# A change to a kernel

A Trainium2 kernel in raw Bass. Each change is traced through the code before it is run; then its result is given, and at the end why.

## The inputs

From the reference program:

~~~python
kernel_name = 'mk_macaron_d1_jaxref_r8_38d75e'
_drawn_inputs = setup_inputs
def setup_inputs(seed: int=0):
    np.random.seed(seed)
    _w = jnp.asarray
    def _L0_attn_setup():
        import jax, jax.numpy as jnp
        import numpy as np
        D_MODEL = 128
        Q_HEADS = 16
        KV_HEADS = 4
        HEAD_DIM = D_MODEL // Q_HEADS
        KV_DIM = HEAD_DIM * KV_HEADS
        GROUPS = Q_HEADS // KV_HEADS
        LN_EPS = 1e-05
        NEG_INF = -10000000000.0
        key = jax.random.key(seed)
        ks = jax.random.split(key, 6)
        b, n = (2, 256)
        def xavier(k, fan_in, fan_out):
            limit = np.sqrt(6.0 / (fan_in + fan_out)).astype(np.float32)
            return jax.random.uniform(k, (fan_in, fan_out), jnp.float32, -limit, limit)
        return {'x': jax.random.normal(ks[0], (b, n, D_MODEL), jnp.float32), 'Wq': xavier(ks[1], D_MODEL, D_MODEL), 'bq': jnp.zeros((D_MODEL,), jnp.float32), 'Wk': xavier(ks[2], D_MODEL, KV_DIM), 'bk': jnp.zeros((KV_DIM,), jnp.float32), 'Wv': xavier(ks[3], D_MODEL, KV_DIM), 'bv': jnp.zeros((KV_DIM,), jnp.float32), 'ln_g': jnp.ones((D_MODEL,), jnp.float32), 'ln_b': jnp.zeros((D_MODEL,), jnp.float32), 'Wo': xavier(ks[4], D_MODEL, D_MODEL), 'bo': jnp.zeros((D_MODEL,), jnp.float32)}
    _L0_attn_in = _L0_attn_setup()
    def _L0_ffn_setup():
        import jax, jax.numpy as jnp
        import numpy as np
        DIM = 128
        HIDDEN = 384
        SCALE = 1.0 / 127.0
        def _dequant(w_int, dtype):
            return w_int.astype(dtype) * jnp.asarray(SCALE, dtype)
        key = jax.random.key(seed)
        k_x, k_g, k_u, k_d = jax.random.split(key, 4)
        x = jax.random.normal(k_x, (4, 256, DIM), dtype=jnp.float32)
        w_gate = jax.random.randint(k_g, (HIDDEN, DIM), -127, 128, dtype=jnp.int32)
        w_up = jax.random.randint(k_u, (HIDDEN, DIM), -127, 128, dtype=jnp.int32)
        w_down = jax.random.randint(k_d, (DIM, HIDDEN), -127, 128, dtype=jnp.int32)
        return {'x': x, 'w_gate': w_gate, 'w_up': w_up, 'w_down': w_down}
    _L0_ffn_in = _L0_ffn_setup()
    _d = {'L0_attn_x': _L0_attn_in['x'], 'L0_attn_Wq': _L0_attn_in['Wq'], 'L0_attn_bq': _L0_attn_in['bq'], 'L0_attn_Wk': _L0_attn_in['Wk'], 'L0_attn_bk': _L0_attn_in['bk'], 'L0_attn_Wv': _L0_attn_in['Wv'], 'L0_attn_bv': _L0_attn_in['bv'], 'L0_attn_ln_g': _L0_attn_in['ln_g'], 'L0_attn_ln_b': _L0_attn_in['ln_b'], 'L0_attn_Wo': _L0_attn_in['Wo'], 'L0_attn_bo': _L0_attn_in['bo'], 'L0_ffn_w_gate': _L0_ffn_in['w_gate'], 'L0_ffn_w_up': _L0_ffn_in['w_up'], 'L0_ffn_w_down': _L0_ffn_in['w_down']}
    _x0 = _d['L0_attn_x']
    _d['L0_attn_x'] = jax.random.normal(jax.random.fold_in(jax.random.key(seed), 1), (8, 512, 128), dtype=_x0.dtype)
    del _x0
    return _d
def setup_inputs(seed=0):
    import zlib
    import numpy as np
    out = dict(_drawn_inputs(seed))
    spreads = {'L0_attn_bq': (0.0, 0.8),
     'L0_attn_bk': (0.0, 0.8),
     'L0_attn_bv': (0.0, 0.8),
     'L0_attn_ln_g': (1.0, 0.6),
     'L0_attn_ln_b': (0.0, 0.8),
     'L0_attn_bo': (0.0, 0.8)}
    factors = {'L0_attn_Wq': 8.0, 'L0_attn_Wk': 8.0, 'L0_attn_Wv': 8.0, 'L0_attn_Wo': 7.215}
    for name, (base, spread) in spreads.items():
        noise = np.random.default_rng([zlib.crc32(name.encode()), seed]).standard_normal(out[name].shape)
        drawn = base * np.exp(spread * noise) if base else spread * noise
        out[name] = jnp.asarray(drawn.astype(out[name].dtype))
    for name, factor in factors.items():
        out[name] = (out[name] * factor).astype(out[name].dtype)
    return out
~~~

## The kernel

This version passes the check below.

~~~python
from contextlib import ExitStack
import numpy as np
import concourse.bass as bass
from concourse import mybir
F32 = mybir.dt.float32
F16 = mybir.dt.float16
BF16 = mybir.dt.bfloat16
I32 = mybir.dt.int32
ALU = mybir.AluOpType
ACT = mybir.ActivationFunctionType
AX = mybir.AxisListType
P = 128
ENTRIES, TOKENS, D = 8, 512, 128
TILES = TOKENS // P
G, H, HD = 4, 4, 8
KB = 32
BLOCKS = TOKENS // KB
CHUNKS = 3
HIDDEN = CHUNKS * P
EPS = 1e-5
WSCALE = 2.0 ** -7
QSCALE = float(HD) ** -0.5
TANH_SCALE = 0.5 * 128.0 / 127.0
FFN_SCALE = 0.25 * (128.0 / 127.0) ** 3
MASKED = -1e30
PROBS_RING = 8
ADDED = 9
PACK = {}
_at = 0
for _name, _n in (("wqkv", G * P + 2 * P), ("wo", D), ("ln_b", P), ("bo", D),
                  ("bq", G), ("bk", 1), ("bv", 1), ("ln_g", 1), ("ident", P), ("mask_s", P), ("mask_t", P),
                  ("eye", KB), ("block", H * HD), ("low_q", 1), ("low_k", 1), ("neg_half", TILES), ("eps", TILES), ("minus_one", TILES), ("zero", 1)):
    PACK[_name] = (_at, _at + _n)
    _at += _n
PACKED = _at
SCORE_TILES = [(t, tuple(range(h, h + n))) for t in range(BLOCKS)
               for n in ((4 if t < 4 else 2 if t < 8 else 1),) for h in range(0, H, n)]
FIRST_HALF = sum(t < BLOCKS // 2 for t, _ in SCORE_TILES)
def spread(stage, pieces, start, end, cost=None):
    cost = cost or [1] * len(pieces)
    total, at, placed = sum(cost), 0, []
    for piece, c in zip(pieces, cost):
        placed.append((start + (end - start) * at / total, (stage,) + piece))
        at += c
    return placed
def timeline():
    placed = spread("S", [("keys", 0)] + [("queries", g) for g in range(G)] + [("values", 0)], *AT_PROJECTIONS)
    scores = spread("S", [("scores", s) for s in range(len(SCORE_TILES))], *AT_SCORES,
                    [KB * (t + 1) * len(heads) + 130 for t, heads in SCORE_TILES])
    placed += scores
    placed += [(scores[FIRST_HALF][0] - 1e-6, ("S", "maxima", 0)), (AT_SCORES[1], ("S", "maxima", 1))]
    probs = spread("P", [("probs", u) for u in range(BLOCKS)], *AT_PROBS,
                   [TOKENS - KB * u + 60 for u in range(BLOCKS)])
    placed += probs
    places = [at for at, _ in probs] + [AT_PROBS[1]] * 2
    placed += [(places[u + 1] + 1e-6, ("P", "mix", u)) for u in range(BLOCKS)]
    placed += [(at, ("B",) + piece) for at, piece in AT_BACK]
    placed += [(at, ("F",) + piece) for at, piece in AT_FRONT]
    return [item for _, item in sorted(placed, key=lambda x: x[0])]
AT_PROJECTIONS = (0.0, 0.07)
AT_SCORES = (0.11, 0.97)
AT_PROBS = (0.03, 0.95)
AT_BACK = [(0.04, ("sums", 0)), (0.10, ("turn_out", 0)), (0.14, ("stats", "inner")), (0.21, ("norm", "inner")),
           (0.24, ("turn", "inner")), (0.30, ("out_proj", 0)), (0.34, ("stats", "ln3")), (0.41, ("norm", "ln3")),
           (0.45, ("turn", "ln3")), (0.52, ("hidden", 0)), (0.55, ("gated", 0)),
           (0.60, ("hidden", 1)), (0.63, ("gated", 1)),
           (0.68, ("hidden", 2)), (0.71, ("gated", 2)), (0.85, ("down", 0))]
AT_FRONT = [(0.01, ("stats", "ln1")), (0.08, ("norm", "ln1")), (0.12, ("turn", "ln1")),
            (0.17, ("hidden", 0)), (0.20, ("gated", 0)),
            (0.26, ("hidden", 1)), (0.29, ("gated", 1)),
            (0.36, ("hidden", 2)), (0.39, ("gated", 2)), (0.55, ("down", 0)), (0.60, ("carry", 0)),
            (0.61, ("stats", "ln2")), (0.70, ("norm", "ln2")), (0.80, ("turn", "ln2"))]
def work_uses(item):
    stage, what, k = item
    n = {"keys": 1, "queries": 1, "values": 1, "scores": 1, "sums": 1, "turn_out": 2, "turn": 1,
         "hidden": 2, "down": 1, "out_proj": 1}.get(what, 0)
    return [(stage, what, k, j) for j in range(n)]
SCORE_BANKS, OTHER_BANKS = 2, 2
UP_ON_GPSIMD = (("F", 0), ("B", 0))
UPS = {stage: [k for s, k in UP_ON_GPSIMD if s == stage] for stage in "FB"}
WORK = SCORE_BANKS + OTHER_BANKS
ST_BANKS = 3
STAGES = "FSPB"
NORM_ON_SCALAR = ("ln1", "ln2", "inner", "ln3")
class Plan:
    def __init__(self, order):
        self.items = order
        uses = [u for item in order for u in work_uses(item)]
        scores = [u for u in uses if u[1] == "scores"]
        others = [u for u in uses if u[1] != "scores"]
        shift = others.index(LN2_TURN) if LN2_TURN in others else 0
        self.slot = {u: i % SCORE_BANKS for i, u in enumerate(scores)}
        self.slot.update({u: SCORE_BANKS + (i - shift) % OTHER_BANKS for i, u in enumerate(others)})
        self.fills, self.rank = [0] * WORK, {}
        for u in uses:
            self.fills[self.slot[u]] += 1
            self.rank[u] = self.fills[self.slot[u]]
LN2_TURN = ("F", "turn", "ln2", 0)
PLANS = {kind: Plan([item for item in timeline() if item[0] in kind]) for kind in ("F", "FS", "FSP", "FSPB", "SPB", "PB", "B")}
UNITS = [(u, g, n) for u in range(BLOCKS) for n in (1 if TOKENS - KB * u > 256 else 2 if TOKENS - KB * u >= 128 else 4,)
         for g in range(0, G, n)]
assert len(UNITS) % ST_BANKS == 0
UNITS_UPTO = [sum(1 for v, _, _ in UNITS if v <= u) for u in range(BLOCKS)]
class Step:
    LEAD = {"F": 2, "S": 1, "P": 0, "B": -1}
    def __init__(self, b, parity):
        self.b, self.parity = b, parity
        self.before = {stage: b + lead for stage, lead in self.LEAD.items()}
        self.stages = STAGES
        if isinstance(b, int):
            self.stages = self.kind(b)
            self.before = {stage: min(max(n, 0), ENTRIES) for stage, n in self.before.items()}
        self.plan = PLANS[self.stages]
    def kind(self, b):
        return "".join(stage for stage in STAGES if 0 <= b + self.LEAD[stage] < ENTRIES)
    def upto(self, stage, per, k):
        return self.before[stage] * per + k
    def slot(self, use):
        return self.plan.slot[use]
    def work(self, use):
        return self.work_before(self.slot(use)) + self.plan.rank[use]
    def work_before(self, slot):
        if isinstance(self.b, int):
            return sum(PLANS[self.kind(b)].fills[slot] for b in range(-2, self.b))
        full = PLANS[STAGES].fills[slot]
        return self.b * full + (sum(PLANS[self.kind(b)].fills[slot] for b in range(-2, 1)) - full)
def wait_for(eng, sem, value):
    if not isinstance(value, int) or value > 0:
        eng.wait_ge(sem, value)
def macaron(nc, x, packed, wgu, wd, out):
    x_v = x.rearrange("e (i p) d -> e p i d", p=P)
    out_v = out.rearrange("e (i p) d -> e p i d", p=P)
    with ExitStack() as ctx:
        def sb(name, shape, dt=F32):
            return ctx.enter_context(nc.sbuf_tensor(name, [P] + shape, dt))
        def sem(name):
            return ctx.enter_context(nc.semaphore(name))
        params = sb("params", [PACKED])
        def par(name):
            a, z = PACK[name]
            return params[:, a:z]
        wgu_i = sb("wgu_i", [2 * HIDDEN], I32)
        wd_i = sb("wd_i", [HIDDEN], I32)
        wgu_s = sb("wgu_s", [2 * HIDDEN], F16)
        wd_s = sb("wd_s", [HIDDEN])
        NQKV = G * P + 2 * P
        w_hi = sb("w_hi", [NQKV], F16)
        w_lo = sb("w_lo", [NQKV], F16)
        wo_g = sb("wo_g", [D])
        wo_hi = sb("wo_hi", [D], F16)
        wo_lo = sb("wo_lo", [D], F16)
        bo_all = sb("bo_all", [D])
        bq_s = sb("bq_s", [G])
        mask_s = sb("mask_s_b", [P], BF16)
        mask_t = sb("mask_t_b", [P], BF16)
        eye = sb("eye_b", [KB], BF16)
        ident = par("ident")
        WK, WV = G * P, G * P + P
        x_in = sb("x_in", [TILES, D])
        x_front = sb("x_front", [TILES, D])
        x_mid = sb("x_mid", [ENTRIES, TILES, D])
        x_att = sb("x_att", [TILES, D])
        y = sb("y", [TILES, D])
        ln = {}
        for name in ("ln1", "ln2", "inner", "ln3"):
            ln[name] = dict(
                bn=sb(f"{name}_bn", [TILES, 6]), mv=sb(f"{name}_mv", [TILES, 2]), rstd=sb(f"{name}_rstd", [TILES]),
                var=sb(f"{name}_var", [TILES]), s_var=sem(f"{name}_var_eps"),
                minus=sb(f"{name}_minus_rstd", [TILES]), s_minus=sem(f"{name}_minus_rstd_ready"),
                shift=sb(f"{name}_shift", [TILES]), s_shift=sem(f"{name}_shift_ready"),
                xn=sb(f"{name}_xn", [TILES, D]), hi=sb(f"{name}_hi", [TOKENS], F16), lo=sb(f"{name}_lo", [TOKENS], F16),
                s_bn=sem(f"{name}_tile_stats"), s_mv=sem(f"{name}_moments"), s_rstd=sem(f"{name}_rstd_ready"),
                s_xn=sem(f"{name}_normalised"), s_hi=sem(f"{name}_high_part"))
        gate = sb("gate", [1])
        attended = sb("attended", [TILES, D])
        ln["ln1"]["src"], ln["ln2"]["src"], ln["inner"]["src"], ln["ln3"]["src"] = x_in, x_front, attended, x_att
        ffn = {}
        for st in "FB":
            ffn[st] = dict(
                th=sb(f"{st}_th", [2, TOKENS]), h=sb(f"{st}_h", [CHUNKS, TOKENS]),
                up=sb(f"{st}_up", [CHUNKS, TOKENS]), s_h=sem(f"{st}_hidden_ready"),
                s_th=sem(f"{st}_tanh_ready"))
        q_hi = sb("q_hi", [2, TOKENS], F16)
        q_f = sb("q_f", [2, TOKENS])
        q_rows = sb("q_rows", [2, BLOCKS, G, KB], F16)
        k_rows = sb("k_rows", [TOKENS], F16)
        k_diag = sb("k_diag", [2, BLOCKS, H, KB], F16)
        v_turned = sb("v_turned", [TOKENS])
        v_diag = sb("v_diag", [2, BLOCKS, H * HD])
        m_all = sb("m_all", [2, H, 8])
        m_parts = sb("m_parts", [2, 2, KB], F16)
        m_turned = sb("m_turned", [2, 2, KB], F16)
        probs = sb("probs", [PROBS_RING, G, TOKENS])
        prob_sum = sb("prob_sum", [G, TOKENS])
        num_t = sb("num_t", [TOKENS])
        den_t = sb("den_t", [TOKENS])
        rden = sb("rden", [TILES * G * H])
        work = ctx.enter_context(nc.psum_tensor("work", [P, WORK, 512], F32))
        mix = ctx.enter_context(nc.psum_tensor("mix", [P, 512], F32))
        st_ps = ctx.enter_context(nc.psum_tensor("st_ps", [P, ST_BANKS, 512], F32))
        def bank(st, use):
            return work[:, st.slot(use), :]
        params_loaded, ints_loaded, x_loaded, y_free = sem("params_loaded"), sem("ints_loaded"), sem("x_loaded"), sem("y_free")
        weights_ready, wo_scaled, w_high, bias_product = sem("weights_ready"), sem("wo_scaled"), sem("w_high"), sem("bias_product")
        k_cleared = sem("k_diag_cleared")
        filled = [sem(f"work{s}_filled") for s in range(WORK)]
        drained = [sem(f"work{s}_drained") for s in range(WORK)]
        q_high, q_done, k_done, k_placed = sem("q_high"), sem("q_rows_ready"), sem("k_rows_ready"), sem("k_diag_ready")
        v_done = sem("v_diag_ready")
        m_high, m_split, m_turn, m_in_rows = sem("m_high"), sem("m_split"), sem("m_turned_ready"), sem("m_in_q_rows")
        st_filled, exp_done, mix_done, sum_done = sem("st_filled"), sem("exp_done"), sem("mix_done"), sem("prob_sum_done")
        num_out = sem("num_out")
        x_mid_done = sem("x_mid_done")
        SETUP = 9
        block = ctx.enter_context(nc.Block())
        def run(eng, piece):
            for b in range(-2, 1):
                step(eng, piece, Step(b, b % 2))
            with eng.Fori(1, 4, 2) as b:
                step(eng, piece, Step(b, 1))
                step(eng, piece, Step(b + 1, 0))
            for b in range(5, ENTRIES + 1):
                step(eng, piece, Step(b, b % 2))
        def st_tile(st, e, n, w):
            return st_ps[:, e % ST_BANKS, 0:n * w].rearrange("p (j w) -> p j w", w=w)
        def step(eng, piece, st):
            for item in st.plan.items:
                piece(st, *item)
        def wait_drained(eng, st, use):
            eng.wait_ge(drained[st.slot(use)], st.work(use))
        def wait_filled(eng, st, use):
            eng.wait_ge(filled[st.slot(use)], st.work(use))
        def entry(t, e):
            return t[:, e] if isinstance(e, int) else t[:, bass.ds(e, 1)].rearrange("p e i d -> p (e i) d")
        @block.sync
        def _(sp):
            sp.dma_start(x_in[:, :, :], x_v[0]).then_inc(x_loaded, 16)
            sp.dma_start(params[:, :], packed).then_inc(params_loaded, 16)
            sp.dma_start(wgu_i[:, :], wgu).then_inc(ints_loaded, 16)
            sp.dma_start(wd_i[:, :], wd).then_inc(ints_loaded, 16)
            def piece(st, stage, what, k):
                if (stage, what) == ("F", "down") and (not isinstance(st.b, int) or st.b + 3 < ENTRIES):
                    wait_drained(sp, st, (stage, what, k, 0))
                    sp.dma_start(x_in[:, :, :], x_v[bass.ds(st.b + 3, 1)].rearrange("a p i d -> p (a i) d")
                                 ).then_inc(x_loaded, 16)
                if what == "maxima":
                    sp.wait_ge(m_turn, st.upto("S", 2, k + 1))
                    for g in range(G):
                        for part in range(2):
                            row = 3 * HD + part
                            sp.dma_start(
                                q_rows[row:row + 3 * KB + 1:KB, 1 - st.parity, 8 * k:8 * k + 8, g, :],
                                m_turned[KB * g:KB * g + KB, k, part, :]).then_inc(m_in_rows, 16)
                if (stage, what) == ("B", "down"):
                    wait_drained(sp, st, (stage, what, k, 0))
                    sp.dma_start(out_v[bass.ds(st.b - 1, 1)].rearrange("a p i d -> p (a i) d"), y[:, :, :]
                                 ).then_inc(y_free, 16)
            run(sp, piece)
            sp.wait_ge(y_free, 16 + 16 * ENTRIES)
        @block.tensor
        def _(pe):
            mm = nc.tensor.matmul
            pe.wait_ge(params_loaded, 16)
            mm(mix[:, 0:D], par("ln_b"), par("wo"), start=True, stop=True).then_inc(bias_product, 1)
            pe.wait_ge(weights_ready, SETUP)
            pe.wait_ge(k_cleared, 1)
            def begin(st, use, after=None):
                if after and st.slot(after) != st.slot(use):
                    wait_drained(pe, st, after)
                wait_for(pe, drained[st.slot(use)], st.work(use) - 1)
                return bank(st, use)
            def turn_tiles(st, use, src, after=None):
                ps = begin(st, use, after)
                for i in range(TILES):
                    last = nc.tensor.transpose(ps[:, P * i:P * i + P], src[:, P * i:P * i + P], ident)
                last.then_inc(filled[st.slot(use)], 1)
            def three_passes(ps, w_a, w_b, x_a, x_b, start):
                mm(ps, w_a, x_a, start=start, stop=False, skip_group_check=True)
                mm(ps, w_a, x_b, start=False, stop=False, skip_group_check=True)
                return mm(ps, w_b, x_a, start=False, stop=True, skip_group_check=True)
            def piece(st, stage, what, k):
                uses = work_uses((stage, what, k))
                if what in ("keys", "queries", "values"):
                    x2 = ln["ln2"]
                    a = {"keys": WK, "queries": P * k, "values": WV}[what]
                    if what == "keys":
                        s = PLANS["FSPB"].slot[LN2_TURN]
                        if st.slot(uses[0]) != s:
                            pe.wait_ge(drained[s], st.work_before(s))
                    ps = begin(st, uses[0])
                    three_passes(ps, w_hi[:, a:a + P], w_lo[:, a:a + P], x2["hi"][:, :], x2["lo"][:, :], True
                                 ).then_inc(filled[st.slot(uses[0])], 1)
                elif what == "scores":
                    t, heads = SCORE_TILES[k]
                    n = KB * (t + 1)
                    if k == 0:
                        pe.wait_ge(q_done, st.upto("S", G, G))
                        pe.wait_ge(k_placed, st.upto("S", 1, 1))
                    ps = begin(st, uses[0])
                    for j, h in enumerate(heads):
                        mm(ps[:, n * j:n * j + n], q_rows[:, 1 - st.parity, t, :, :], k_diag[:, 1 - st.parity, 0:t + 1, h, :],
                           start=(j == 0), stop=False, skip_group_check=True)
                    diag = ps[:, 0:n * len(heads)].rearrange("p (j n) -> p j n", n=n)[:, :, n - KB:n]
                    mm(diag, mask_s[:, :], eye[:, :].unsqueeze(1).to_broadcast([P, len(heads), KB]),
                       start=False, stop=True, skip_group_check=True).then_inc(filled[st.slot(uses[0])], 1)
                elif what == "probs":
                    if k == 0:
                        pe.wait_ge(m_in_rows, st.upto("P", 2 * 2 * G * 16, 2 * 2 * G * 16))
                    w = TOKENS - KB * k
                    for e, (u, g, n) in enumerate(UNITS):
                        if u != k:
                            continue
                        wait_for(pe, exp_done, st.upto("P", len(UNITS), e + 1 - ST_BANKS))
                        o = st_tile(st, e, n, w)
                        for j in range(n):
                            mm(o[:, j, :], k_diag[:, st.parity, u, :, :], q_rows[:, st.parity, u:BLOCKS, g + j, :],
                               start=(j == 0), stop=False, skip_group_check=True)
                        mm(o[:, :, 0:KB], mask_t[:, :], eye[:, :].unsqueeze(1).to_broadcast([P, n, KB]),
                           start=False, stop=True, skip_group_check=True).then_inc(st_filled, 1)
                elif what == "mix":
                    w = TOKENS - KB * k
                    pe.wait_ge(exp_done, st.upto("P", len(UNITS), UNITS_UPTO[k]))
                    if k == 0:
                        pe.wait_ge(v_done, st.upto("P", 1, 1))
                        wait_for(pe, num_out, st.upto("P", 1, 0))
                    for g in range(G):
                        last = mm(mix[KB * g:KB * g + KB, KB * k:TOKENS], v_diag[:, st.parity, k, :], probs[:, k % PROBS_RING, g, 0:w],
                                  start=(k == 0), stop=(k == BLOCKS - 1), skip_group_check=True)
                    last.then_inc(mix_done, 1)
                elif what == "sums":
                    pe.wait_ge(sum_done, st.upto("B", ADDED, ADDED))
                    ps = begin(st, uses[0])
                    for g in range(G):
                        mm(ps[KB * g:KB * g + KB, :], par("block"), prob_sum[:, g, :], start=True, stop=False,
                           skip_group_check=True)
                    for u in range(ADDED, BLOCKS):
                        for g in range(G):
                            last = mm(ps[KB * g:KB * g + KB, KB * u:TOKENS], par("block"),
                                      probs[:, u % PROBS_RING, g, 0:TOKENS - KB * u], start=False, stop=(u == BLOCKS - 1),
                                      skip_group_check=True)
                    last.then_inc(filled[st.slot(uses[0])], 1)
                elif what == "turn_out":
                    pe.wait_ge(num_out, st.upto("B", 1, 1))
                    turn_tiles(st, uses[0], num_t)
                    turn_tiles(st, uses[1], den_t, after=("B", "sums", 0, 0))
                elif what == "turn":
                    L = ln[k]
                    pe.wait_ge(L["s_xn"], st.upto(stage, 1, 1))
                    turn_tiles(st, uses[0], L["xn"][:, :, :].rearrange("p i d -> p (i d)"))
                elif what == "hidden":
                    L, F = ln["ln1" if stage == "F" else "ln3"], ffn[stage]
                    for j in range(2):
                        ps = begin(st, uses[j], (stage, "turn", "ln1" if stage == "F" else "ln3", 0) if k == j == 0 else None)
                        w = wgu_s[:, HIDDEN * j + P * k:HIDDEN * j + P * k + P]
                        mm(ps, w, L["hi"][:, :], start=True, stop=False)
                        mm(ps, w, L["lo"][:, :], start=False, stop=True).then_inc(filled[st.slot(uses[j])], 1)
                elif what == "down":
                    F = ffn[stage]
                    n, after = len(UPS[stage]), None
                    if n:
                        pe.wait_ge(F["s_h"], st.upto(stage, n, n))
                    if n < CHUNKS:
                        k_last = max(c for c in range(CHUNKS) if c not in UPS[stage])
                        after = (stage, "hidden", k_last, 1)
                    ps = begin(st, uses[0], after)
                    for i in range(TILES):
                        for c in range(CHUNKS):
                            last = mm(ps[:, P * i:P * i + P], F["h"][:, c, P * i:P * i + P], wd_s[:, P * c:P * c + P],
                                      start=(i == 0 and c == 0), stop=(c == CHUNKS - 1), skip_group_check=True)
                    last.then_inc(filled[st.slot(uses[0])], 1)
                elif what == "out_proj":
                    L = ln["inner"]
                    ps = begin(st, uses[0], after=("B", "turn", "inner", 0))
                    for i in range(TILES):
                        o, t = ps[:, P * i:P * i + P], slice(P * i, P * i + P)
                        mm(o, L["hi"][:, t], wo_hi[:, :], start=(i == 0), stop=False, skip_group_check=True)
                        mm(o, L["hi"][:, t], wo_lo[:, :], start=False, stop=False, skip_group_check=True)
                        last = mm(o, L["lo"][:, t], wo_hi[:, :], start=False, stop=True, skip_group_check=True)
                    last.then_inc(filled[st.slot(uses[0])], 1)
            run(pe, piece)
        @block.scalar
        def _(act):
            activate = nc.scalar.activation
            act.wait_ge(weights_ready, SETUP)
            def piece(st, stage, what, k):
                uses = work_uses((stage, what, k))
                if what in ("keys", "queries"):
                    if what == "keys":
                        i, scale, bias = 0, 1.0, par("bk")
                        wait_for(act, q_done, st.upto("S", G, 0))
                    else:
                        i, scale, bias = (k + 1) % 2, QSCALE, bq_s[:, k:k + 1]
                        if k == 1:
                            act.wait_ge(k_done, st.upto("S", 1, 1))
                        elif k > 1:
                            act.wait_ge(q_done, st.upto("S", G, k - 1))
                    wait_filled(act, st, uses[0])
                    activate(q_hi[:, i, :], bank(st, uses[0]), ACT.Identity, bias=bias, scale=scale).then_inc(q_high, 1)
                    activate(q_f[:, i, :], bank(st, uses[0]), ACT.Identity, bias=bias, scale=scale
                             ).then_inc(drained[st.slot(uses[0])], 1)
                elif what == "values":
                    wait_filled(act, st, uses[0])
                    activate(v_turned[:, :], bank(st, uses[0]), ACT.Identity, bias=par("bv")).then_inc(drained[st.slot(uses[0])], 1)
                elif what == "probs":
                    w = TOKENS - KB * k
                    wait_for(act, mix_done, st.upto("P", BLOCKS, k + 1 - PROBS_RING))
                    if k >= PROBS_RING:
                        act.wait_ge(sum_done, st.upto("P", ADDED, min(max(k + 1 - PROBS_RING, 2), ADDED)))
                    elif k == 0:
                        wait_for(act, sum_done, st.upto("P", ADDED, 0))
                    for e, (u, g, n) in enumerate(UNITS):
                        if u != k:
                            continue
                        act.wait_ge(st_filled, st.upto("P", len(UNITS), e + 1))
                        activate(probs[:, k % PROBS_RING, g:g + n, 0:w], st_tile(st, e, n, w), ACT.Exp
                                 ).then_inc(exp_done, 1)
                elif what == "norm" and k in NORM_ON_SCALAR:
                    L = ln[k]
                    act.wait_ge(L["s_shift"], st.upto(stage, 1, 1))
                    for i in range(TILES):
                        last = activate(L["xn"][:, i, :], L["src"][:, i, :], ACT.Identity, bias=L["shift"][:, i:i + 1],
                                        scale=L["rstd"][:, i:i + 1])
                    last.then_inc(L["s_xn"], 1)
                elif what == "sums":
                    act.wait_ge(mix_done, st.upto("B", BLOCKS, BLOCKS))
                    nc.scalar.copy(num_t[:, :], mix[:, :]).then_inc(num_out, 1)
                    wait_filled(act, st, uses[0])
                    nc.scalar.copy(den_t[:, :], bank(st, uses[0])).then_inc(drained[st.slot(uses[0])], 1)
                elif what == "turn":
                    wait_filled(act, st, uses[0])
                    nc.scalar.copy(ln[k]["hi"][:, :], bank(st, uses[0])).then_inc(ln[k]["s_hi"], 1)
                elif what == "hidden":
                    F = ffn[stage]
                    wait_filled(act, st, uses[0])
                    activate(F["th"][:, k % 2, :], bank(st, uses[0]), ACT.Tanh, scale=TANH_SCALE).then_inc(F["s_th"], 1)
                    if (stage, k) in UP_ON_GPSIMD:
                        wait_filled(act, st, uses[1])
                        nc.scalar.copy(F["up"][:, k, :], bank(st, uses[1])).then_inc(drained[st.slot(uses[1])], 1)
            run(act, piece)
        @block.vector
        def _(dve):
            v = nc.vector
            dve.wait_ge(params_loaded, 16)
            v.tensor_copy(w_hi[:, :], par("wqkv")).then_inc(w_high, 1)
            v.tensor_scalar(wo_g[:, :], par("wo"), par("ln_g"), None, ALU.mult).then_inc(wo_scaled, 1)
            v.tensor_copy(mask_s[:, :], par("mask_s")).then_inc(weights_ready, 1)
            v.tensor_copy(mask_t[:, :], par("mask_t")).then_inc(weights_ready, 1)
            v.tensor_copy(eye[:, :], par("eye")).then_inc(weights_ready, 1)
            v.tensor_scalar(bq_s[:, :], par("bq"), QSCALE, None, ALU.mult).then_inc(weights_ready, 1)
            dve.wait_ge(w_high, 1)
            v.tensor_tensor(w_lo[:, :], par("wqkv"), w_hi[:, :], ALU.subtract).then_inc(weights_ready, 1)
            dve.wait_ge(wo_scaled, 1)
            v.tensor_copy(wo_hi[:, :], wo_g[:, :]).then_inc(w_high, 1)
            dve.wait_ge(w_high, 2)
            v.tensor_tensor(wo_lo[:, :], wo_g[:, :], wo_hi[:, :], ALU.subtract).then_inc(weights_ready, 1)
            dve.wait_ge(bias_product, 1)
            v.tensor_tensor(bo_all[:, :], mix[:, 0:D], par("bo"), ALU.add).then_inc(weights_ready, 1)
            dve.wait_ge(ints_loaded, 32)
            v.tensor_scalar(wgu_s[:, :], wgu_i[:, :], WSCALE, None, ALU.mult).then_inc(weights_ready, 1)
            v.tensor_scalar(wd_s[:, :], wd_i[:, :], WSCALE, None, ALU.mult).then_inc(weights_ready, 1)
            dve.wait_ge(weights_ready, SETUP)
            dve.wait_ge(k_cleared, 1)
            def piece(st, stage, what, k):
                uses = work_uses((stage, what, k))
                if what in ("keys", "queries"):
                    wait_drained(dve, st, uses[0])
                    i = 0 if what == "keys" else (k + 1) % 2
                    o, low, s = ((k_rows[:, :].rearrange("p (u c) -> p u c", c=KB), par("low_k"), k_done)
                                 if what == "keys" else (q_rows[:, 1 - st.parity, :, k, :], par("low_q"), q_done))
                    v.scalar_tensor_tensor(out=o, in0=q_hi[:, i, :].rearrange("p (u c) -> p u c", c=KB), scalar=low,
                                           in1=q_f[:, i, :].rearrange("p (u c) -> p u c", c=KB),
                                           op0=ALU.mult, op1=ALU.add).then_inc(s, 1)
                if what == "keys":
                    dve.wait_ge(k_done, st.upto("S", 1, 1))
                    for h in range(H):
                        r = slice(KB * h, KB * h + KB)
                        last = v.tensor_copy(k_diag[r, 1 - st.parity, :, h, :], k_rows[r, :].rearrange("p (u c) -> p u c", c=KB))
                    last.then_inc(k_placed, 1)
                elif what == "values":
                    wait_drained(dve, st, uses[0])
                    v.transpose(v_diag[:, 1 - st.parity, :, :].rearrange("p u c -> p (u c)"), v_turned[:, :]).then_inc(v_done, 1)
                elif what == "scores":
                    t, heads = SCORE_TILES[k]
                    n, nh = KB * (t + 1), len(heads)
                    wait_filled(dve, st, uses[0])
                    v.tensor_reduce(m_all[:, t // 8, heads[0]:heads[0] + nh, t % 8],
                                    bank(st, uses[0])[:, 0:n * nh].rearrange("p (j n) -> p j n", n=n), AX.X, ALU.max
                                    ).then_inc(drained[st.slot(uses[0])], 1)
                elif what == "maxima":
                    last_tile = (FIRST_HALF if k == 0 else len(SCORE_TILES)) - 1
                    wait_drained(dve, st, ("S", "scores", last_tile, 0))
                    m = m_all[:, k, :, :].rearrange("p h t -> p (h t)")
                    v.tensor_copy(m_parts[:, k, 0, :], m).then_inc(m_high, 1)
                    dve.wait_ge(m_high, st.upto("S", 2, k + 1))
                    v.tensor_tensor(m_parts[:, k, 1, :], m, m_parts[:, k, 0, :], ALU.subtract).then_inc(m_split, 1)
                    dve.wait_ge(m_split, st.upto("S", 2, k + 1))
                    wait_for(dve, m_in_rows, st.upto("S", 4 * G * 16, 0))
                    v.transpose(m_turned[:, k, :, :].rearrange("p a c -> p (a c)"),
                                m_parts[:, k, :, :].rearrange("p a c -> p (a c)")).then_inc(m_turn, 1)
                elif what == "turn_out":
                    wait_filled(dve, st, uses[1])
                    v.reciprocal(rden[:, :], bank(st, uses[1]).rearrange("p (c d) -> p c d", d=HD)[:, :, 0]
                                 ).then_inc(drained[st.slot(uses[1])], 1)
                    wait_drained(dve, st, uses[1])
                    v.tensor_tensor(attended[:, :, :].rearrange("p i (c d) -> p (i c) d", d=HD),
                                    bank(st, uses[0]).rearrange("p (c d) -> p c d", d=HD),
                                    rden[:, :].unsqueeze(2).to_broadcast([P, TILES * G * H, HD]), ALU.mult
                                    ).then_inc(drained[st.slot(uses[0])], 1)
                elif what == "stats":
                    L = ln[k]
                    if k == "ln1":
                        dve.wait_ge(x_loaded, st.upto("F", 16, 16))
                    else:
                        wait_drained(dve, st, {"ln2": ("F", "down", 0, 0), "inner": ("B", "turn_out", 0, 0),
                                               "ln3": ("B", "out_proj", 0, 0)}[k])
                    for i in range(TILES):
                        v.bn_stats(L["bn"][:, i, :], L["src"][:, i, :]).then_inc(L["s_bn"], 1)
                    dve.wait_ge(L["s_bn"], st.upto(stage, TILES, TILES))
                    v.memset(gate[:, :], 0.0)
                    for i in range(TILES):
                        v.bn_aggr(L["mv"][:, i, :], L["bn"][:, i, :]).then_inc(L["s_mv"], 1)
                elif what == "norm" and k not in NORM_ON_SCALAR:
                    L = ln[k]
                    dve.wait_ge(L["s_rstd"], st.upto(stage, 1, 1))
                    for i in range(TILES):
                        last = v.tensor_scalar(L["xn"][:, i, :], L["src"][:, i, :], L["mv"][:, i, 0:1], L["rstd"][:, i:i + 1],
                                               ALU.subtract, ALU.mult)
                    last.then_inc(L["s_xn"], 1)
                elif what == "turn":
                    L = ln[k]
                    dve.wait_ge(L["s_hi"], st.upto(stage, 1, 1))
                    v.tensor_tensor(L["lo"][:, :], bank(st, uses[0]), L["hi"][:, :], ALU.subtract
                                    ).then_inc(drained[st.slot(uses[0])], 1)
                elif what == "gated":
                    uses = work_uses((stage, "hidden", k))
                    F = ffn[stage]
                    dve.wait_ge(F["s_th"], st.upto(stage, CHUNKS, k + 1))
                    v.scalar_tensor_tensor(out=F["h"][:, k, :], in0=F["th"][:, k % 2, :], scalar=1.0, in1=bank(st, uses[0]),
                                           op0=ALU.add, op1=ALU.mult).then_inc(drained[st.slot(uses[0])], 1)
                    if (stage, k) not in UP_ON_GPSIMD:
                        wait_filled(dve, st, uses[1])
                        wait_drained(dve, st, uses[0])
                        v.tensor_tensor(F["h"][:, k, :], F["h"][:, k, :], bank(st, uses[1]), ALU.mult
                                        ).then_inc(drained[st.slot(uses[1])], 1)
                elif what == "down":
                    wait_filled(dve, st, uses[0])
                    if stage == "B":
                        dve.wait_ge(y_free, 16 + st.upto("B", 16, 0))
                    else:
                        wait_for(dve, x_mid_done, st.upto("F", 1, 0))
                    o, res = (x_front, x_in) if stage == "F" else (y, x_att)
                    v.scalar_tensor_tensor(out=flat(o), in0=bank(st, uses[0]), scalar=FFN_SCALE, in1=flat(res),
                                           op0=ALU.mult, op1=ALU.add).then_inc(drained[st.slot(uses[0])], 1)
                elif what == "out_proj":
                    wait_filled(dve, st, uses[0])
                    dve.wait_ge(x_mid_done, st.upto("B", 1, 1))
                    v.tensor_tensor(x_att[:, :, :], bank(st, uses[0]).rearrange("p (i d) -> p i d", d=D), entry(x_mid, st.b - 1),
                                    ALU.add).then_inc(drained[st.slot(uses[0])], 1)
            def flat(t):
                return t[:, :, :].rearrange("p i d -> p (i d)")
            run(dve, piece)
        @block.gpsimd
        def _(pool):
            g_ = nc.gpsimd
            g_.memset(k_diag[:, :, :, :, :], 0.0).then_inc(k_cleared, 1)
            g_.memset(y[:, 0, 0:1], 0.0).then_inc(y_free, 16)
            pool.wait_ge(weights_ready, SETUP)
            def piece(st, stage, what, k):
                uses = work_uses((stage, what, k))
                if what == "mix" and k < ADDED:
                    w = TOKENS - KB * k
                    pool.wait_ge(exp_done, st.upto("P", len(UNITS), UNITS_UPTO[k]))
                    e = probs[:, k % PROBS_RING, :, 0:w]
                    if k == 0:
                        if "B" in st.stages:
                            wait_filled(pool, st, ("B", "sums", 0, 0))
                        g_.tensor_tensor(prob_sum[:, :, 0:KB], e[:, :, 0:KB],
                                         par("zero").unsqueeze(2).to_broadcast([P, G, KB]), ALU.add).then_inc(sum_done, 1)
                    elif k == 1:
                        g_.tensor_tensor(prob_sum[:, :, KB:TOKENS], probs[:, 0, :, KB:TOKENS], e, ALU.add).then_inc(sum_done, 1)
                    else:
                        pool.wait_ge(sum_done, st.upto("P", ADDED, k))
                        o = prob_sum[:, :, KB * k:TOKENS]
                        g_.tensor_tensor(o, o, e, ALU.add).then_inc(sum_done, 1)
                elif what == "stats":
                    L = ln[k]
                    pool.wait_ge(L["s_mv"], st.upto(stage, TILES, TILES))
                    g_.tensor_tensor(L["var"][:, :], L["mv"][:, :, 1], par("eps"), ALU.add).then_inc(L["s_var"], 1)
                    pool.wait_ge(L["s_var"], st.upto(stage, 1, 1))
                    g_.tensor_tensor(L["rstd"][:, :], L["var"][:, :], par("neg_half"), ALU.pow).then_inc(L["s_rstd"], 1)
                    if k in NORM_ON_SCALAR:
                        pool.wait_ge(L["s_rstd"], st.upto(stage, 1, 1))
                        g_.tensor_tensor(L["minus"][:, :], L["rstd"][:, :], par("minus_one"), ALU.mult).then_inc(L["s_minus"], 1)
                        pool.wait_ge(L["s_minus"], st.upto(stage, 1, 1))
                        g_.tensor_tensor(L["shift"][:, :], L["mv"][:, :, 0], L["minus"][:, :], ALU.mult).then_inc(L["s_shift"], 1)
                elif what == "gated" and (stage, k) in UP_ON_GPSIMD:
                    F = ffn[stage]
                    for j in range(2):
                        wait_drained(pool, st, (stage, "hidden", k, j))
                    g_.tensor_tensor(F["h"][:, k, :], F["h"][:, k, :], F["up"][:, k, :], ALU.mult
                                     ).then_inc(F["s_h"], 1)
                elif what == "carry":
                    wait_drained(pool, st, ("F", "down", 0, 0))
                    g_.tensor_tensor(entry(x_mid, st.b + 2), x_front[:, :, :],
                                     bo_all[:, :].unsqueeze(1).to_broadcast([P, TILES, D]), ALU.add).then_inc(x_mid_done, 1)
            run(pool, piece)
    return nc
def layout(inputs):
    f = {n[len("L0_attn_"):]: np.asarray(a) for n, a in inputs.items() if n.startswith("L0_attn_")}
    one = np.float32
    def rows(w, keep):
        o = np.zeros(w.shape[:-2] + (H, 4, HD), one)
        for slot in range(3):
            o[..., slot, :] = w
        return o.reshape(keep + (-1,))
    wq, wk = rows(f["Wq"].reshape(D, G, H, HD), (D,)), rows(f["Wk"].reshape(D, H, HD), (D,))
    bq = rows(f["bq"].reshape(G, H, HD), (G,)).T
    wv, bv = np.zeros((D, H, H, HD), one), np.zeros((H, H, HD), one)
    for h in range(H):
        wv[:, h, h], bv[h, h] = f["Wv"][:, HD * h:HD * h + HD], f["bv"][HD * h:HD * h + HD]
    bk = rows(f["bk"].reshape(H, HD), ())
    bk = bk.reshape(H, 4, HD)
    bk[:, 3, 0:2] = -1.0
    row = np.arange(P)
    slot = (row // HD) % 4
    a, k = np.arange(P)[:, None], np.arange(P)[None, :] % KB
    cols = {
        "wqkv": np.concatenate([wq, wk, wv.reshape(D, P)], 1), "wo": f["Wo"], "ln_b": np.repeat(f["ln_b"][:, None], P, 1),
        "bo": np.repeat(f["bo"][None], P, 0), "bv": bv.reshape(P, 1), "bq": bq, "bk": bk.reshape(P, 1),
        "ln_g": f["ln_g"][:, None], "ident": np.eye(P, dtype=one),
        "mask_s": np.where((a < KB) & (a > k), one(MASKED), one(0)),
        "mask_t": np.where((a < KB) & (a < k), one(MASKED), one(0)),
        "eye": np.eye(P, KB, dtype=one), "block": (row[:, None] // KB == np.arange(H * HD)[None] // HD).astype(one),
        "low_q": np.where(slot == 2, one(-1), one(0))[:, None], "low_k": np.where(slot == 1, one(-1), one(0))[:, None],
        "neg_half": np.full((P, TILES), -0.5, one), "eps": np.full((P, TILES), EPS, one),
        "minus_one": np.full((P, TILES), -1, one), "zero": np.zeros((P, 1), one),
    }
    packed = np.empty((P, PACKED), one)
    for name, (lo, hi) in PACK.items():
        packed[:, lo:hi] = cols[name]
    wg, wu, wd = (np.asarray(inputs["L0_ffn_" + n]) for n in ("w_gate", "w_up", "w_down"))
    wgu = np.ascontiguousarray(np.concatenate([wg, wu], 0).T)
    wd = np.ascontiguousarray(wd.T.reshape(CHUNKS, P, D).transpose(1, 0, 2).reshape(P, HIDDEN))
    return np.ascontiguousarray(f["x"]), packed, wgu, wd
def kernel(**inputs):
    import concourse.bacc as bacc
    from concourse.bass_utils import run_bass_kernel_spmd
    nc = bacc.Bacc("TRN2", target_bir_lowering=False, num_devices=1)
    arrays, args = {}, []
    for name, a in zip(("x", "packed", "wgu", "wd"), layout(inputs)):
        arrays[name] = a
        args.append(nc.dram_tensor(name, a.shape, mybir.dt.from_np(a.dtype), kind="ExternalInput").ap())
    out = nc.dram_tensor("out", (ENTRIES, TOKENS, D), F32, kind="ExternalOutput").ap()
    macaron(nc, *args, out)
    r = run_bass_kernel_spmd(nc, [arrays], core_ids=[0])
    return r.results[0]["out"]
~~~

## The check

Each version is built for the chip and then run in the instruction-level simulator with its race detector on. The run must end, and the outputs must be finite and agree with the reference within bounds. A version can fail by a data race, a semaphore race, a deadlock, NaN or inf, wrong values, a read of memory that it has not written, or a refusal by the build. The simulator fills memory that was never written with NaN and refuses most reads of bytes that still belong to an earlier tile. The race detector takes semaphore waits and drains, with what follows from them, as order. Queue order serves between TensorE's matmuls and transposes, except in the row-tile case below; on another engine it does not order a compute instruction's write after an earlier compute instruction's read, whatever the distance. It also counts as data races, when nothing orders them, two engines on one PSUM bank and 32-partition quadrant, reads included; two matmuls from different row tiles of one tiling mode into one bank and quadrant; and two Pool instructions in which different Q7 cores both read or both write the same 16 partitions, the cores being counted from each operand's start partition. A wait on an engine's compute instruction covers its earlier compute instructions. Most reads of SBUF or PSUM bytes last written under another tensor's name are refused, padding included.

## Change 1, to the kernel above

~~~diff
--- before.py
+++ after.py
@@ -17,6 +17,7 @@
 BLOCKS = TOKENS // KB
 CHUNKS = 3
 HIDDEN = CHUNKS * P
+LAST_CHUNK = CHUNKS - 1
 EPS = 1e-5
 WSCALE = 2.0 ** -7
 QSCALE = float(HD) ** -0.5
@@ -60,20 +61,22 @@
 AT_PROJECTIONS = (0.0, 0.07)
 AT_SCORES = (0.11, 0.97)
 AT_PROBS = (0.03, 0.95)
-AT_BACK = [(0.04, ("sums", 0)), (0.10, ("turn_out", 0)), (0.14, ("stats", "inner")), (0.21, ("norm", "inner")),
+AT_BACK = [(0.04, ("sums", 0)), (0.045, ("sums", 1)), (0.10, ("turn_out", 0)), (0.14, ("stats", "inner")), (0.21, ("norm", "inner")),
            (0.24, ("turn", "inner")), (0.30, ("out_proj", 0)), (0.34, ("stats", "ln3")), (0.41, ("norm", "ln3")),
            (0.45, ("turn", "ln3")), (0.52, ("hidden", 0)), (0.55, ("gated", 0)),
            (0.60, ("hidden", 1)), (0.63, ("gated", 1)),
-           (0.68, ("hidden", 2)), (0.71, ("gated", 2)), (0.85, ("down", 0))]
+           (0.68, ("hidden", 2)), (0.71, ("gated", 2)), (0.8, ("down", 0)), (0.83, ("down", 1)), (0.85, ("down", 2))]
 AT_FRONT = [(0.01, ("stats", "ln1")), (0.08, ("norm", "ln1")), (0.12, ("turn", "ln1")),
             (0.17, ("hidden", 0)), (0.20, ("gated", 0)),
             (0.26, ("hidden", 1)), (0.29, ("gated", 1)),
-            (0.36, ("hidden", 2)), (0.39, ("gated", 2)), (0.55, ("down", 0)), (0.60, ("carry", 0)),
+            (0.36, ("hidden", 2)), (0.39, ("gated", 2)), (0.48, ("down", 0)), (0.5, ("down", 1)), (0.55, ("down", 2)), (0.60, ("carry", 0)),
             (0.61, ("stats", "ln2")), (0.70, ("norm", "ln2")), (0.80, ("turn", "ln2"))]
 def work_uses(item):
     stage, what, k = item
     n = {"keys": 1, "queries": 1, "values": 1, "scores": 1, "sums": 1, "turn_out": 2, "turn": 1,
          "hidden": 2, "down": 1, "out_proj": 1}.get(what, 0)
+    if what in ("sums", "down") and k > 0:
+        n = 0
     return [(stage, what, k, j) for j in range(n)]
 SCORE_BANKS, OTHER_BANKS = 2, 2
 UP_ON_GPSIMD = (("F", 0), ("B", 0))
@@ -239,8 +242,8 @@
             sp.dma_start(wgu_i[:, :], wgu).then_inc(ints_loaded, 16)
             sp.dma_start(wd_i[:, :], wd).then_inc(ints_loaded, 16)
             def piece(st, stage, what, k):
-                if (stage, what) == ("F", "down") and (not isinstance(st.b, int) or st.b + 3 < ENTRIES):
-                    wait_drained(sp, st, (stage, what, k, 0))
+                if (stage, what, k) == ("F", "down", LAST_CHUNK) and (not isinstance(st.b, int) or st.b + 3 < ENTRIES):
+                    wait_drained(sp, st, (stage, what, 0, 0))
                     sp.dma_start(x_in[:, :, :], x_v[bass.ds(st.b + 3, 1)].rearrange("a p i d -> p (a i) d")
                                  ).then_inc(x_loaded, 16)
                 if what == "maxima":
@@ -251,8 +254,8 @@
                             sp.dma_start(
                                 q_rows[row:row + 3 * KB + 1:KB, 1 - st.parity, 8 * k:8 * k + 8, g, :],
                                 m_turned[KB * g:KB * g + KB, k, part, :]).then_inc(m_in_rows, 16)
-                if (stage, what) == ("B", "down"):
-                    wait_drained(sp, st, (stage, what, k, 0))
+                if (stage, what, k) == ("B", "down", LAST_CHUNK):
+                    wait_drained(sp, st, (stage, what, 0, 0))
                     sp.dma_start(out_v[bass.ds(st.b - 1, 1)].rearrange("a p i d -> p (a i) d"), y[:, :, :]
                                  ).then_inc(y_free, 16)
             run(sp, piece)
@@ -328,17 +331,18 @@
                                   start=(k == 0), stop=(k == BLOCKS - 1), skip_group_check=True)
                     last.then_inc(mix_done, 1)
                 elif what == "sums":
-                    pe.wait_ge(sum_done, st.upto("B", ADDED, ADDED))
-                    ps = begin(st, uses[0])
-                    for g in range(G):
-                        mm(ps[KB * g:KB * g + KB, :], par("block"), prob_sum[:, g, :], start=True, stop=False,
-                           skip_group_check=True)
-                    for u in range(ADDED, BLOCKS):
+                    use = (stage, what, 0, 0)
+                    if k == 0:
+                        pe.wait_ge(sum_done, st.upto("B", ADDED, ADDED))
+                        begin(st, use)
+                    ps = bank(st, use)
+                    for u in [None] if k == 0 else range(ADDED, BLOCKS):
                         for g in range(G):
-                            last = mm(ps[KB * g:KB * g + KB, KB * u:TOKENS], par("block"),
-                                      probs[:, u % PROBS_RING, g, 0:TOKENS - KB * u], start=False, stop=(u == BLOCKS - 1),
-                                      skip_group_check=True)
-                    last.then_inc(filled[st.slot(uses[0])], 1)
+                            o, e = ((ps[KB * g:KB * g + KB, :], prob_sum[:, g, :]) if k == 0 else
+                                    (ps[KB * g:KB * g + KB, KB * u:TOKENS], probs[:, u % PROBS_RING, g, 0:TOKENS - KB * u]))
+                            last = mm(o, par("block"), e, start=(k == 0), stop=(u == BLOCKS - 1), skip_group_check=True)
+                    if k == 1:
+                        last.then_inc(filled[st.slot(use)], 1)
                 elif what == "turn_out":
                     pe.wait_ge(num_out, st.upto("B", 1, 1))
                     turn_tiles(st, uses[0], num_t)
@@ -356,18 +360,20 @@
                         mm(ps, w, L["lo"][:, :], start=False, stop=True).then_inc(filled[st.slot(uses[j])], 1)
                 elif what == "down":
                     F = ffn[stage]
-                    n, after = len(UPS[stage]), None
-                    if n:
-                        pe.wait_ge(F["s_h"], st.upto(stage, n, n))
-                    if n < CHUNKS:
-                        k_last = max(c for c in range(CHUNKS) if c not in UPS[stage])
-                        after = (stage, "hidden", k_last, 1)
-                    ps = begin(st, uses[0], after)
+                    use, after = (stage, what, 0, 0), None
+                    if k in UPS[stage]:
+                        pe.wait_ge(F["s_h"], st.upto(stage, len(UPS[stage]), UPS[stage].index(k) + 1))
+                    else:
+                        after = (stage, "hidden", k, 1)
+                    if k == 0:
+                        begin(st, use, after)
+                    elif after:
+                        wait_drained(pe, st, after)
                     for i in range(TILES):
-                        for c in range(CHUNKS):
-                            last = mm(ps[:, P * i:P * i + P], F["h"][:, c, P * i:P * i + P], wd_s[:, P * c:P * c + P],
-                                      start=(i == 0 and c == 0), stop=(c == CHUNKS - 1), skip_group_check=True)
-                    last.then_inc(filled[st.slot(uses[0])], 1)
+                        last = mm(bank(st, use)[:, P * i:P * i + P], F["h"][:, k, P * i:P * i + P], wd_s[:, P * k:P * k + P],
+                                  start=(i == 0 and k == 0), stop=(k == LAST_CHUNK), skip_group_check=True)
+                    if k == LAST_CHUNK:
+                        last.then_inc(filled[st.slot(use)], 1)
                 elif what == "out_proj":
                     L = ln["inner"]
                     ps = begin(st, uses[0], after=("B", "turn", "inner", 0))
@@ -422,10 +428,13 @@
                                         scale=L["rstd"][:, i:i + 1])
                     last.then_inc(L["s_xn"], 1)
                 elif what == "sums":
-                    act.wait_ge(mix_done, st.upto("B", BLOCKS, BLOCKS))
-                    nc.scalar.copy(num_t[:, :], mix[:, :]).then_inc(num_out, 1)
-                    wait_filled(act, st, uses[0])
-                    nc.scalar.copy(den_t[:, :], bank(st, uses[0])).then_inc(drained[st.slot(uses[0])], 1)
+                    if k == 0:
+                        act.wait_ge(mix_done, st.upto("B", BLOCKS, BLOCKS))
+                        nc.scalar.copy(num_t[:, :], mix[:, :]).then_inc(num_out, 1)
+                    else:
+                        use = (stage, what, 0, 0)
+                        wait_filled(act, st, use)
+                        nc.scalar.copy(den_t[:, :], bank(st, use)).then_inc(drained[st.slot(use)], 1)
                 elif what == "turn":
                     wait_filled(act, st, uses[0])
                     nc.scalar.copy(ln[k]["hi"][:, :], bank(st, uses[0])).then_inc(ln[k]["s_hi"], 1)
@@ -542,7 +551,8 @@
                         wait_drained(dve, st, uses[0])
                         v.tensor_tensor(F["h"][:, k, :], F["h"][:, k, :], bank(st, uses[1]), ALU.mult
                                         ).then_inc(drained[st.slot(uses[1])], 1)
-                elif what == "down":
+                elif what == "down" and k == LAST_CHUNK:
+                    uses = [(stage, what, 0, 0)]
                     wait_filled(dve, st, uses[0])
                     if stage == "B":
                         dve.wait_ge(y_free, 16 + st.upto("B", 16, 0))
~~~

### Trace

1. The hunks in order.
   - `LAST_CHUNK = CHUNKS - 1` is 2.
   - `AT_BACK` gains ("sums",1) at 0.045. B down becomes three items at 0.8, 0.83 and 0.85.
   - `AT_FRONT` splits F down into items at 0.48, 0.5 and 0.55.
   - `work_uses` gives no bank use to sums or down with k > 0.
   - sync: the x_in load and the y store now act on the last down item and wait for use (stage, down, 0, 0).
   - tensor, sums: k=0 adds `prob_sum` with start; k=1 adds the probs of u=9..15 and increments `filled`.
   - tensor, down: one chunk per item; `begin` runs at k=0 and `filled` is incremented at k=2.
   - scalar, sums: the num_t copy is at k=0, the den_t copy at k=1.
   - vector, down: only at k=2, on use (stage, down, 0, 0).

2. Names and operands. `F["h"][:, k, ...]`, `wd_s[:, P*k:...]`, `par("block")` and `prob_sum` are the same tensors as before, with the same shapes. `UPS` and `LAST_CHUNK` are module globals. On DVE, down with k<2 falls through to `out_proj`, which does not match, so nothing is issued. Builder legality is unchanged.

3. Sums accumulation. Do other uses fall between sums 0 (0.04) and sums 1 (0.045)? Projections are six pieces over 0 to 0.07: 0, 0.0117, 0.0233, 0.035, 0.0467, 0.0583. Queries 2 is before 0.04 and queries 3 after 0.045, so no bank use lies between. The group's start=True matmuls go to four separate quadrants of one bank, and k=1 adds with start=False, so the partial sums survive.

4. Probs ring. Sums 1 reads ring slots 1..7. Is ACT kept from overwriting slot 1 early? Probs 1 comes at 0.03 + 0.92·572/5312 ≈ 0.129. Before it, ACT executes sums 1, whose `wait_filled(act, st, use)` covers every PE read. Slot 0 (u=8) is not read by sums and stays behind the `sum_done` wait. `prob_sum` is rewritten by Pool in mix 0 at about 0.129, behind `wait_filled(pool, st, ("B", "sums", 0, 0))`, which sums 1 now increments after both parts. This closes.

5. Down operands. F has `UPS["F"] = [0]`. For k=0, PE waits `F["s_h"]` up to one per entry, the Pool product for h[:,0]. For k=1 and k=2 it waits for the drain of (hidden, k, 1), the DVE product that writes h[:,k]. Start is set only at i=0, k=0. It clears the bank's bits, and the other column groups of chunk 0 find clear bits and overwrite. The Trainium skill's PSUM page describes exactly that per-element behaviour, so the arithmetic is right.

6. Slot shift. At 0.80, B down 0 and F turn ln2 tie. The sort is stable and B items are placed first, so B down 0 precedes the turn. The other-bank uses of FSPB are then, by index: 0 keys, 1 q0, 2 q1, 3 q2, 4 sums, 5 q3, 6 values, 7–8 turn_out, 9 F turn ln1, 10–11 F hidden 0, 12 B turn inner, 13–14 F hidden 1, 15 out_proj, 16–17 F hidden 2, 18 B turn ln3, 19 F down, 20–21 B hidden 0, 22–23 B hidden 1, 24–25 B hidden 2, 26 B down, 27 F turn ln2. `shift` is 27, so odd indices take slot 2 and even ones slot 3. Keys moves to slot 3 while the ln2 turn stays in slot 2. Is the lo part still awaited? `if st.slot(uses[0]) != s: pe.wait_ge(drained[s], st.work_before(s))` now fires and covers the turn, the last slot-2 use of the previous step. It closes.

7. B down 0 (slot 3) to B down 2: only index 27, in slot 2, lies between. Its slot was last used at 25 (B hidden 2, j=1), drained by gated 2 at 0.71. No wait there reaches for B down's own drain.

8. F down 0 to F down 2, in the same way. The sorted places are 0.48 F down 0, 0.5 F down 1, 0.52 B hidden 0, 0.55 B gated 0, then 0.55 F down 2. B hidden 0 has two uses, indices 20 and 21. Does either need F down's bank? F down is index 19, slot 2; hidden 0 with j=1 is index 21, slot 2 as well.

9. Values. Slot-2 fills before b=1: kind F has 9 other uses with ln2 at 8, giving 5; FS and FSP have 15 with ln2 at 14, giving 8 each. The total is 21. In FSPB step b=1, index 19 is the tenth odd one, rank 10, value 31; index 21 has value 32. For hidden 0, j=1, `begin` runs `wait_for(pe, drained[st.slot(use)], st.work(use) - 1)`, that is drained[2] >= 31.

10. Who supplies the 31st increment? Each use drains once. F down's drain is DVE's `scalar_tensor_tensor` at k == LAST_CHUNK, after `wait_filled(dve, st, uses[0])`, i.e. filled[2] >= 31. That is incremented only under `if k == LAST_CHUNK: last.then_inc(filled[st.slot(use)], 1)` in F down 2, which PE's stream places after B hidden 0. PE stands at the wait, so F down 2 is never issued. Could another use of slot 2 push the count up? Index 21 itself and all later ones come behind the same wait. Hidden 0 j=0 drains slot 3. Score tiles use slots 0 and 1. None can.

11. Earlier steps. Steps b = -2, -1 and 0 have no B items, so nothing lies between F down 0 and F down 2 there, and they run through. In the former order, F down was a single item at 0.55, with no use interposed between its begin and its fill.

12. Weighing. The sums split, ring, turn shift and down arithmetic hold up. The circle at b=1 is certain on every schedule, since it follows from PE's own program order: PE waits for DVE's drain of F down, and DVE waits for a fill that PE issues later. No race or wrong read is met before it. The forecast is a hang at the first full step.

Verdict before the run: it deadlocks (chance of passing: 3 in 100).

### Result

The version deadlocked.

~~~text
DeadlockException: Deadlock detected!
simulate(): machine quiescent with 15 timeline(s) still parked — deadlock:
  Core 0: PE waits for ACT, ACT waits for PE.
  The program has branches, so an instruction said to be still to come may never run.
  Core 0: PE is stuck at I-1432 (Matmult, kernel.py:359): work2_drained (Sem151) is 30 and must be >= 31. ACT I-4284 (Activation, kernel.py:405) adds 1 on each pass of its loop, and ACT is stuck in that loop at I-4490; 65 more instructions would add to it.
  Core 0: ACT is stuck at I-4490 (TensorCopy, kernel.py:447): work2_filled (Sem147) is 30 and must be >= 32. PE I-995 (Matmult, kernel.py:283) adds 1 on each pass of its loop, and PE is stuck in that loop at I-1432; 65 more instructions would add to it.
  Core 0: SP is stuck at I-7618 (FusedRegOps, jus
~~~

## Trying a fix

Steps 8 to 10 found this fault. PE's stop at work2_drained, 30 against 31, is B `hidden` 0, j=1, waiting for F `down`'s drain; ACT's work2_filled, 30 against 32, waits for that same hidden use. `(0.55, ("down", 2))` puts the needed fill behind it.

~~~diff
--- before.py
+++ after.py
@@ -70,5 +70,5 @@
             (0.17, ("hidden", 0)), (0.20, ("gated", 0)),
             (0.26, ("hidden", 1)), (0.29, ("gated", 1)),
-            (0.36, ("hidden", 2)), (0.39, ("gated", 2)), (0.48, ("down", 0)), (0.5, ("down", 1)), (0.55, ("down", 2)), (0.60, ("carry", 0)),
+            (0.36, ("hidden", 2)), (0.39, ("gated", 2)), (0.48, ("down", 0)), (0.5, ("down", 1)), (0.51, ("down", 2)), (0.60, ("carry", 0)),
             (0.61, ("stats", "ln2")), (0.70, ("norm", "ln2")), (0.80, ("turn", "ln2"))]
 def work_uses(item):
~~~

All three F `down` items now precede B `hidden` 0 at 0.52, so the fill for drain 31 is issued before PE waits for it. Use indices and slots stay as traced. B `down` holds slot 3 while the ln2 turn uses slot 2, so it cannot form the same circle. B `hidden` 0, j=0, shares slot 3 with the ln3 turn, and its `begin` covers the low part. The remaining risk is a later race that the hang concealed. Chance of passing: 92 in 100.

The patched version passed the check.

The run confirms that F `down` 2 ahead of B `hidden` 0 cures the circle and that the slots of step 6 pass; it was not run on a chip. All three `down` items and the split sums remain. The patch gives up B `hidden` 0 between `down` 1 and `down` 2. B `down` needs no mending: of the uses in slots 2 and 3, only the ln2 turn, in the other slot, lies inside it; the score tiles, probs and mix items there use slots 0 and 1 or banks outside `work`.

## Why change 1 failed

The rule comes from the code's waits and program order: an in-order engine cannot pass a wait for a drain that needs a fill which it issues later. Before the change F `down` was one item, so no use came between its `begin` and its fill. A chip would hang too: the Trainium skill's page on debugging hangs lists unsatisfiable semaphore waits as a cause.

The trace in hindsight. The forecast was right, and by the real cause. Steps 8 to 10 decided it.

Step 11 is false in "nothing lies between F down 0 and F down 2 there": score tiles lie there at b=-1 and b=0, and probs and mix items at b=0. They use slots 0 and 1 or banks outside `work`, so its conclusion that these steps run through stands, and the stop at value 31 agrees.

The sums split and the accumulation by chunks, closed in steps 3 to 5, also stand in the patched version. So does the keys placement of step 6, since the patched version keeps B down 0 ahead of the ln2 turn and ran with it to the end. The same holds for step 7, where that turn lies inside the B down group but in the other slot.

To carry over. When one PSUM use is split into several scheduled pieces with the fill signalled on the last, list every wait that the engine which issues the fill meets between the first and last piece, with those of later uses of the same slot. A wait there that needs the split use's own drain can never be met; a wait for an earlier drain of the slot can.
